# A change to a kernel

A Trainium2 kernel in raw Bass. Each change is traced through the code before it is run; then its result is given, and at the end why.

## The inputs

From the reference program:

~~~python
kernel_name = 'mk_cond_resid_d2_seqx_r2_80887e'
_drawn_inputs = setup_inputs
def setup_inputs(seed: int=0):
    np.random.seed(seed)
    _w = jnp.asarray
    def _rec_inputs():
        import jax
        import jax.numpy as jnp
        _rk = jax.random.key(seed)
        x = 0.5 + 0.2887 * jax.random.normal(jax.random.fold_in(_rk, 1), (2, 2048, 512), jnp.float32)
        _lenS = 2048 - jax.random.randint(jax.random.fold_in(_rk, 7), (2,), 0, max(1, 2048 // 4) + 1, jnp.int32)
        _lenS2 = 2048 - jax.random.randint(jax.random.fold_in(_rk, 8), (2,), 0, max(1, 2048 // 4) + 1, jnp.int32)
        condB_zX = jax.random.uniform(jax.random.fold_in(_rk, 11), (2,), jnp.float32, 0.0, 0.983423)
        condB_zY = jax.random.uniform(jax.random.fold_in(_rk, 12), (2,), jnp.float32, 0.0, 0.979075)
        condB_zR = jax.random.uniform(jax.random.fold_in(_rk, 13), (2,), jnp.float32, 0.0, 0.9968)
        itok_B_0_2 = jax.random.randint(jax.random.fold_in(_rk, 14), (2,), 0, 3, jnp.int32)
        return (x, condB_zX, condB_zY, condB_zR, itok_B_0_2)
    x, condB_zX, condB_zY, condB_zR, itok_B_0_2 = _rec_inputs()
    def _L0_cond_setup():
        import jax, jax.numpy as jnp
        import numpy as np
        key = jax.random.key(seed)
        k1, k2, k3, k4 = jax.random.split(key, 4)
        B, H, W = (64, 512, 512)
        return {'y': jax.random.uniform(k1, (B, H, W), dtype=jnp.float32), 'zX': jax.random.uniform(k2, (B, 1), dtype=jnp.float32), 'zY': jax.random.uniform(k3, (B, 1), dtype=jnp.float32), 'zR': jax.random.uniform(k4, (B, 1), dtype=jnp.float32), 'dx': 1, 'dy': 1}
    _L0_cond_all = _L0_cond_setup()
    _L0_cond_in = {k: v for k, v in _L0_cond_all.items() if k in ()}
    del _L0_cond_all
    def _L1_cond_setup():
        import jax, jax.numpy as jnp
        import numpy as np
        NEG_INF = -1e+30
        key = jax.random.key(seed)
        k1, k2, k3, k4, k5 = jax.random.split(key, 5)
        B, S, D, A = (16, 512, 512, 128)
        hidden = jax.random.normal(k1, (B, S, D), dtype=jnp.float32)
        W1 = jax.random.normal(k2, (D, A), dtype=jnp.float32) / np.sqrt(D)
        b1 = jax.random.normal(k3, (A,), dtype=jnp.float32) * 0.01
        v = jax.random.normal(k4, (A,), dtype=jnp.float32) / np.sqrt(A)
        prompt_type_ids = jax.random.randint(k5, (B,), 0, 3, dtype=jnp.int32)
        return {'hidden': hidden, 'W1': W1, 'b1': b1, 'v': v, 'prompt_type_ids': prompt_type_ids}
    _L1_cond_all = _L1_cond_setup()
    _L1_cond_in = {k: v for k, v in _L1_cond_all.items() if k in ('W1', 'b1', 'v')}
    del _L1_cond_all
    return {'x': x, 'condB_zX': condB_zX, 'condB_zY': condB_zY, 'condB_zR': condB_zR, 'itok_B_0_2': itok_B_0_2, 'L1_cond_W1': _L1_cond_in['W1'], 'L1_cond_b1': _L1_cond_in['b1'], 'L1_cond_v': _L1_cond_in['v']}
def setup_inputs(seed=0):
    import zlib
    import numpy as np
    out = dict(_drawn_inputs(seed))
    spreads = {}
    factors = {}
    for name, (base, spread) in spreads.items():
        noise = np.random.default_rng([zlib.crc32(name.encode()), seed]).standard_normal(out[name].shape)
        drawn = base * np.exp(spread * noise) if base else spread * noise
        out[name] = jnp.asarray(drawn.astype(out[name].dtype))
    for name, factor in factors.items():
        out[name] = (out[name] * factor).astype(out[name].dtype)
    return out
~~~

## The kernel

This version passes the check below. Parts that the changes do not touch are left out, as marked.

~~~python
from contextlib import ExitStack
import concourse.bass as bass
from concourse import mybir
NB = 2
S = 2048
D = 512
A = 128
P = 128
DC = D // P
R = P - 2
KG = 8
GB = 4
FULL = 2 * KG
REST = S - FULL * R
HALF = P // 2
PAIRS = NB * KG + 1
LAST = NB * FULL
TILES = LAST + 1
BIG = 1.0e30
V_MAX = 20.0
CLAMP = 80.0
XS = 4
OS = 6
SINGLE = 28
WHOLE = 5
TYPES = 3
HALVES = (slice(0, D // 2), slice(D // 2, D))
ORDER = (0, 2, 1, 3)
FIRST = 1
ASIDE = (3,) + tuple(range(5, 17))
def build(nc, x, zX, zY, zR, itok, W1, b1, v, out):
    f32, i32 = mybir.dt.float32, mybir.dt.int32
    ALU, ACT = mybir.AluOpType, mybir.ActivationFunctionType
    ctx = ExitStack()
    with ctx:
        def sb(name, shape, dt=f32):
            return ctx.enter_context(nc.sbuf_tensor(name, shape, dt))
        def pb(name, shape):
            return ctx.enter_context(nc.psum_tensor(name, shape, f32))
        def sem(name):
            return ctx.enter_context(nc.semaphore(name))
        X1 = sb("X1", [P, TILES, D])
        xin3 = sb("xin3", [P, XS * 2 * 3 * D])
        x3 = xin3[:, :].rearrange("p (s h q d) -> p s h q d", s=XS, h=2, q=3)
        xin = x3[:, :, :, 1, :]
        XT = sb("XT", [P, S])[:, :]
        lr = sb("lr", [P, 3, 2, D])
        sq = sb("sq", [P, 3, 2, D])
        x1T = sb("x1T", [P, 2, DC, GB * P])
        outs = sb("outs", [P, OS, D])
        hT = sb("hT", [A, GB * P])
        hTz = sb("hTz", [A, P])
        M4 = sb("M4", [P, 2, GB, P])
        Mz = sb("Mz", [P, P])
        ident = sb("ident", [P, P])
        offd = sb("offd", [P, P])
        tri = sb("tri", [P, 3, P])
        maskT = sb("maskT", [P, 2, P])
        triC = sb("triC", [P, P])
        onesC = sb("onesC", [P, 2, P])
        scl = sb("scl", [P, 2])
        nscl = sb("nscl", [P, 2])
        bia = sb("bia", [P, 2])
        W1s = sb("W1s", [P, DC, A])
        vb = sb("vb", [A, 2])
        vabs = sb("vabs", [A, 1])
        z = sb("z", [P, 3, 3])
        cdia = sb("cdia", [P, 3])
        off = sb("off", [P, 2])
        nzR = sb("nzR", [P, 3])
        one = sb("one", [P, 1])
        spare = sb("spare", [P, 1])
        cnti = sb("cnti", [P, FULL + 2], i32)
        cnt = sb("cnt", [P, FULL + 2])
        e = sb("e", [P, TILES])
        sc = sb("sc", [P, LAST])
        cs = sb("cs", [P, NB, FULL + 1])
        fac = sb("fac", [P, TILES])
        ti = sb("ti", [1, NB], i32)
        tfrow = sb("tfrow", [1, NB])
        tf = sb("tf", [P, NB])
        t = sb("t", [P, 3, NB])
        allow = sb("allow", [P, 3, NB])
        pen = sb("pen", [P, 3, NB])
        cslope = sb("cslope", [P, NB])
        cbase = sb("cbase", [P, NB])
        f = sb("f", [P, 2])
        fasti = sb("fasti", [P, 1], i32)
        srow = xin3[:, 4 * S:5 * S]
        w0 = xin3[:, 5 * S:6 * S]
# ... lines 91 to 96 left out
        ab = xin3[:, 0:4 * S].rearrange("p (q l) -> p q l", q=4)
        mF = sb("mF", [P, R + FULL * R])
        mB = sb("mB", [P, S + 1])
        nat = outs[:, 0:4, :].rearrange("p (h a) (k d) -> p h (a k) d", h=2, d=P)
        natm = outs[:, 4, 0:P]
        xps = pb("xps", [P, 2, D])
        tps = pb("tps", [P, 2, D])
        U = pb("U", [P, 2, D])
        hps = pb("hps", [P, D])
        sps = pb("sps", [P, D])
        LC, LN = 64, 128
        unit = hTz[0:1, :]
        zrows = XT[:, S // 2:S // 2 + 2 * P]
        zrow = zrows[0:1, 0:3 * NB].rearrange("o (q n) -> o q n", n=NB)
        rows = M4[0:1, 1, 0:2, :]
        zall, col = sps[:, 256:262], sps[:, 268:270]
        zwide = sps[:, 256:256 + 2 * P]
        total, tall = sps[:, 264:265], sps[:, 265:267]
        LT = 272
# ... lines 116 to 173 left out
        s_sc = sem("s_sc")
        s_M = sem("s_M")
        s_cs = sem("s_cs")
        s_tot = sem("s_tot")
        s_row = sem("s_row")
        s_L = sem("s_L")
        s_lc = sem("s_lc")
        s_Lz = sem("s_Lz")
        s_f = sem("s_f")
        s_c = sem("s_c")
        s_cz = sem("s_cz")
        s_cy = sem("s_cy")
        s_Uy = sem("s_Uy")
        s_U = sem("s_U")
        s_o = sem("s_o")
        s_store = [sem(f"s_store{k}") for k in range(OS // 2)]
        s_dve = sem("s_dve")
        s_dg = [sem(f"s_dg{n}") for n in range(NB)]
        s_arg = [sem(f"s_arg{n}") for n in range(NB)]
        s_exp = [sem(f"s_exp{n}") for n in range(NB)]
        s_nat = [sem(f"s_nat{n}") for n in range(NB)]
        s_gst = [sem(f"s_gst{n}") for n in range(NB)]
        block = ctx.enter_context(nc.Block())
        def tiles_of(p):
            return (2 * p,) if p == PAIRS - 1 else (2 * p, 2 * p + 1)
        def kind(p):
            return 2 if p == PAIRS - 1 else p % 2
        def turned_as(i):
            return (i + FIRST) % 2 if i < 2 else i
        def group(k):
            return tuple(range(GB * k, GB * k + GB))
        def in_order(j):
            return LAST if j == LAST else GB * (j // GB) + ORDER[j % GB]
        def place(i):
            k, b = divmod(i, GB)
            return b // 2, R * (2 * k + b % 2)
        def bank(j):
            if j in (LAST - 4, LAST - 3):
                return xps[:, j % 2, :]
            return U[:, j % 2, :]
        def scored(k):
            return sps[:, 0:GB] if k == 0 else hps[:, 0:GB]
        def carried(j):
            i = in_order(j)
            n, r = place(i)
            if r == R * (FULL - 1):
                return HALF * n, LAST
            return 0, i + 1 if i % 2 == 0 else i + GB - 1
        def aside(p):
            return sum(q <= p for q in ASIDE)
        def inside(p):
            return p + 1 - aside(p)
        def home(p):
            return U if p in (1, 3, 5) else xps
        def gone(p):
            return {1: 0, 2: 1, 3: 2, 4: 3, 5: 4, 6: 5}.get(p, p)
        def loads_of(p, h):
            if p == PAIRS - 1:
                return 8 if h == 0 else 0
            if p >= NB:
                return 1 if h == 0 else 0
            return 1
        def loaded(p, h):
            return 16 * sum(loads_of(q, h) for q in range(p % XS, p + 1, XS))
        def stored(q):
            return 16 * sum(1 for j in range(TILES) if j // 2 % 3 == q and (j >= SINGLE or j % 2 == 0)) + (16 if LAST // 2 % 3 == q else 0)
        @block.sync
        def _(sp):
            def load(p):
                to, done = xin[:, p % XS, :, :], s_x[p % XS]
                if p >= XS:
                    q = p - XS
                    sp.wait_ge(s_lr, q + 1)
                    sp.wait_ge(s_side, q + 2)
                    if q in ASIDE:
                        sp.wait_ge(s_ux, aside(q))
                        sp.wait_ge(s_ud, aside(q))
                    else:
                        sp.wait_ge(s_sq, inside(q))
                        sp.wait_ge(s_A, inside(q))
                if p == PAIRS - 1:
                    load_last()
                    return
                if p >= WHOLE:
                    n, r = place(2 * p)
                    rows_of_three = bass.AP(tensor=x.tensor, offset=(n * S + r - 2) * D, ap=[[D, P], [R * D, 2], [1, 3 * D]])
                    sp.dma_start(x3[:, p % XS, :, :, :].rearrange("p h q d -> p h (q d)"), rows_of_three).then_inc(done[0], 16)
                    return
                if p >= NB:
                    n, r = place(2 * p)
                    rows_of_one = bass.AP(tensor=x.tensor, offset=(n * S + r - 1) * D, ap=[[D, P], [R * D, 2], [1, D]])
                    sp.dma_start(to, rows_of_one).then_inc(done[0], 16)
                    return
                for h in (FIRST, 1 - FIRST):
                    if p == 0 and h != FIRST:
                        load_coefficients()
                    n, r = place(2 * p + h)
                    up = 2 if r == 0 else 0
                    sp.dma_start(to[up:P, h, :], x[n, r - 1 + up:r - 1 + P, :]).then_inc(done[h], 16)
            def load_coefficients():
                sp.wait_ge(s_zset, 1)
                sp.dma_start(zrow[:, 1, :], zY.rearrange("(o n) -> o n", o=1)).then_inc(s_small, 16)
                sp.dma_start(zrow[:, 2, :], zR.rearrange("(o n) -> o n", o=1)).then_inc(s_small, 16)
            def load_last():
                done = s_x[(PAIRS - 1) % XS][0]
                to = x3[:, (PAIRS - 1) % XS, 0, :, :]
                for n in range(NB):
                    at = HALF * n
                    for q in range(3):
                        up = REST + 1 if q < 2 else REST
                        sp.dma_start(to[at:at + up, q, :], x[n, S - REST - 2 + q:S - REST - 2 + q + up, :]).then_inc(done, 16)
                    sp.dma_start(to[at + REST:at + REST + 1, 2, :], x[n, S - 2:S - 1, :]).then_inc(done, 16)
            def load_near():
                p = 3
                n, r = place(2 * p)
                for q in (0, 2):
                    rows_of_two = bass.AP(tensor=x.tensor, offset=(n * S + r - 2 + q) * D, ap=[[D, P], [R * D, 2], [1, D]])
                    sp.dma_start(x3[:, p, :, q, :], rows_of_two).then_inc(s_near, 16)
            def store(j):
                n, r = place(in_order(j))
                sp.wait_ge(s_o, j + 2)
                both = out[:, r:r + R, :].rearrange("n r d -> r n d")
                sp.dma_start(both, outs[1:R + 1, j % OS:j % OS + 2, :]).then_inc(s_store[j // 2 % 3], 16)
            def store_single(j):
                src, done = outs[:, j % OS, :], s_store[j // 2 % 3]
                sp.wait_ge(s_o, TILES + 1 if j == LAST else j + 1)
                if j == LAST:
                    sp.dma_start(out[0, S - REST:S, :], src[1:REST + 1, :]).then_inc(done, 16)
                else:
                    n, r = place(in_order(j))
                    sp.dma_start(out[n, r:r + R, :], src[1:R + 1, :]).then_inc(done, 16)
            load(0)
            load(1)
            load(2)
            load(3)
            sp.dma_start(W1s[:, :, :], W1.rearrange("(c p) a -> p c a", p=P)).then_inc(s_w, 16)
            load_near()
            for p in range(4, 2 * XS - 1):
                load(p)
            for k in range(KG):
                j = GB * (k - 1)
                for h in range(2):
# ... lines 316 to 318 left out
                    if k >= 1:
                        store(j + 2 * h)
            for j in range(SINGLE, TILES):
                store_single(j)
            for q in range(OS // 2):
                sp.wait_ge(s_store[q], stored(q))
            sp.wait_ge(s_touch, 32)
        def x_there(eng, p, h):
            if loads_of(p, h) > 0:
                eng.wait_ge(s_x[p % XS][h], loaded(p, h))
            if p < NB and h == 0:
                eng.wait_ge(s_edge, 32)
        @block.scalar
        def _(act):
# ... lines 333 to 342 left out
            def sides(p, hs):
                act_to, act_from = lr[:, p % 3, hs, 0:D:D - 1], xin[:, p % XS, hs, 1:D - 1:D - 3]
                nc.scalar.activation(act_to, act_from, ACT.Copy, scale=2.0).then_inc(s_side, 1)
            def squared_first():
                act.wait_ge(s_off, 1)
                nc.scalar.activation(cdia[:, 0:2], off[:, :], ACT.Identity, bias=one[:, 0:1]).then_inc(s_dia, 1)
                for h, s_done in ((FIRST, s_sq0), (1 - FIRST, s_sq)):
                    x_there(act, 0, h)
                    nc.scalar.activation(sq[:, 0, h, :], xin[:, 0, h, :], ACT.Square).then_inc(s_done, 1)
                    sides(0, slice(h, h + 1))
            def squared(p):
                w = len(tiles_of(p))
                for h in range(w):
                    x_there(act, p, h)
                if p >= 3:
                    act.wait_ge(s_ev, p - 2)
                nc.scalar.activation(sq[:, p % 3, 0:w, :], xin[:, p % XS, 0:w, :], ACT.Square).then_inc(s_sq, 1)
                sides(p, slice(0, w))
            def factor_of_x(p):
                n, w = kind(p), len(tiles_of(p))
                for h in range(w):
                    x_there(act, p, h)
                act.wait_ge(s_ev, gone(p))
                if n == 2:
                    act.wait_ge(s_cz2, 4)
                else:
                    act.wait_ge(s_tri, 2)
                nc.scalar.activation(home(p)[:, 0:w, :], xin[:, p % XS, 0:w, :], ACT.Identity,
                                     bias=cdia[:, n:n + 1], scale=nzR[:, n:n + 1]).then_inc(s_u, 1)
                sides(p, slice(0, w))
            def keep_x1T(i):
                k = i // GB
                b = i - GB * k
                act.wait_ge(s_T, turned_as(i) + 1)
                if k >= 2:
                    act.wait_ge(s_h, k)
                nc.scalar.activation(x1T[:, k % 2, :, b * P:(b + 1) * P],
                                     tps[:, i % 2, :].rearrange("p (c t) -> p c t", c=DC), ACT.Copy).then_inc(s_xT, 1)
            def tanh(k):
                act.wait_ge(s_h, k + 2)
                if k >= 1:
                    act.wait_ge(s_s, k)
                if k == 0:
                    act.wait_ge(s_vb, 1)
                nc.scalar.activation(hT[:, :], hps[:, :], ACT.Tanh, bias=vb[:, 1:2]).then_inc(s_hT, 1)
            def tanh_last():
                act.wait_ge(s_hz, 1)
                nc.scalar.activation(hTz[:, :], xps[:, 0, 0:P], ACT.Tanh, bias=vb[:, 1:2]).then_inc(s_hzT, 1)
            def exp(k):
                i = GB * k
                act.wait_ge(s_s, k + 1)
                if k == 0:
                    act.wait_ge(s_bia, 2)
                nc.scalar.activation(e[:, i:i + GB], scored(k), ACT.Exp,
                                     bias=bia[:, 0:1], scale=scl[:, 0:1]).then_inc(s_e, 1)
            def keep_scores(k):
                i = GB * k
                act.wait_ge(s_s, k + 1)
                nc.scalar.activation(sc[:, i:i + GB], scored(k), ACT.Copy).then_inc(s_sc, 1)
            def exp_last():
                act.wait_ge(s_s, KG + 1)
                nc.scalar.activation(e[:, LAST:TILES], sps[:, LAST:TILES], ACT.Exp,
                                     bias=bia[:, 1:2], scale=scl[:, 1:2]).then_inc(s_e, 1)
            def weights(k, which=range(GB)):
                act.wait_ge(s_e, k + 1)
                if k >= 2:
                    act.wait_ge(s_U, GB * (k - 1))
                if k == 0:
                    act.wait_ge(s_msk, 2)
                for m in which:
                    i = in_order(GB * k + m)
                    nc.scalar.activation(M4[:, k % 2, i - GB * k, :], maskT[:, 0, :], ACT.Copy, scale=e[:, i:i + 1]).then_inc(s_M, 1)
            def weights_last():
                act.wait_ge(s_e, KG + 1)
                nc.scalar.activation(Mz[:, :], maskT[:, 1, :], ACT.Copy, scale=e[:, LAST:TILES]).then_inc(s_M, 1)
            def total_as_row(k):
                i = GB * k
                act.wait_ge(s_tot, k + 1)
                act.wait_ge(s_M, GB * k + GB)
                nc.scalar.activation(e[0:1, i:i + GB], sps[0:1, LT + i:LT + i + GB], ACT.Copy).then_inc(s_row, 1)
            def counted(k):
                act.wait_ge(s_L, k + 1)
                for h in range(2):
                    i = GB * k + h
                    nc.scalar.activation(sps[:, LN + i:LN + i + 3:2], sps[:, LC + i:LC + i + 3:2], ACT.Copy,
                                         scale=cnt[:, 2 * k + h:2 * k + h + 1]).then_inc(s_lc, 1)
            def carry(j):
                at, to = carried(j)
                act.wait_ge(s_U, j + 1)
                act.wait_ge(s_T, to + 1)
                nc.scalar.activation(X1[at:at + 1, to, :], bank(j)[0:1, :], ACT.Copy).then_inc(s_cz, 1)
            def carry_last():
                at, to = carried(LAST - 1)
                act.wait_ge(s_U, LAST)
                act.wait_ge(s_T, to + 1)
                for cols in HALVES:
                    nc.scalar.activation(X1[at:at + 1, to, cols], bank(LAST - 1)[0:1, cols], ACT.Copy).then_inc(s_cy, 1)
            def columns():
                act.wait_ge(s_col, 1)
                nc.scalar.activation(vb[:, :], col, ACT.Copy).then_inc(s_vb, 1)
                nc.scalar.activation(vabs[:, :], col[:, 0:1], ACT.Abs).then_inc(s_vabs, 1)
                act.wait_ge(s_ti, 16)
                nc.scalar.activation(tfrow[:, :], ti[:, :], ACT.Copy).then_inc(s_tf, 1)
            def masks():
                act.wait_ge(s_sel, 1)
                other = maskT[0:HALF, 1, HALF:P]
                nc.scalar.activation(other, other, ACT.Copy, scale=0.0).then_inc(s_mk, 1)
                act.wait_ge(s_mk, 1)
                nc.scalar.activation(triC[:, :], maskT[:, 1, :], ACT.Copy).then_inc(s_mk, 1)
                act.wait_ge(s_mk, 2)
                for to in (triC[0:1, 1:P], triC[HALF:HALF + 1, HALF + 1:P]):
                    nc.scalar.activation(to, to, ACT.Copy, scale=0.0).then_inc(s_mk, 1)
                nc.scalar.activation(maskT[:, 0, 0:1], scl[:, 0:1], ACT.Copy).then_inc(s_mk, 1)
                act.wait_ge(s_mk, 5)
                nc.scalar.activation(maskT[0:1, 0, 0:1], one[0:1, 0:1], ACT.Copy).then_inc(s_msk, 1)
            def first_carries():
                for n in range(NB):
                    i = 2 * n
                    act.wait_ge(s_T, turned_as(i) + 1)
                    nc.scalar.activation(X1[0:1, i, :], one[0:1, 0:1].to_broadcast([1, D]), ACT.Copy, scale=0.0).then_inc(s_c, 1)
            def halves():
                act.wait_ge(s_tri, 2)
                each = zall.rearrange("p (q n) -> p q n", n=NB)
                for n in range(NB):
                    half = slice(HALF * n, HALF * (n + 1))
                    nc.scalar.activation(z[half, :, 2:3], each[half, :, n:n + 1], ACT.Copy).then_inc(s_zlast, 1)
            def halves_taken():
                act.wait_ge(s_zlast, 2)
                to = cdia[:, 2:3]
                nc.scalar.activation(nzR[:, 2:3], z[:, 2, 2:3], ACT.Copy, scale=-1.0).then_inc(s_cz2, 1)
                nc.scalar.activation(to, z[:, 0, 2:3], ACT.Identity, bias=one[:, 0:1], scale=-2.0).then_inc(s_cz2, 1)
                act.wait_ge(s_cz2, 2)
                nc.scalar.activation(spare[:, :], z[:, 1, 2:3], ACT.Identity, bias=to, scale=-2.0).then_inc(s_cz2, 1)
                act.wait_ge(s_cz2, 3)
                nc.scalar.activation(to, z[:, 2, 2:3], ACT.Identity, bias=spare[:, 0:1], scale=1.0).then_inc(s_cz2, 1)
            def biases():
                act.wait_ge(s_v1, 1)
                act.wait_ge(s_nscl, 1)
                for q in range(2):
                    nc.scalar.activation(bia[:, q:q + 1], total, ACT.Copy, scale=nscl[:, q:q + 1]).then_inc(s_bia, 1)
            squared_first()
            act.dma_start(ti[:, :], itok.rearrange("(o n) -> o n", o=1)).then_inc(s_ti, 16)
# ... lines 485 to 499 left out
            act.wait_ge(s_scl, 1)
            nc.scalar.activation(nscl[:, :], scl[:, :], ACT.Copy, scale=-1.0).then_inc(s_nscl, 1)
            for i in (4, 5):
                keep_x1T(i)
# ... lines 504 to 507 left out
                keep_x1T(i)
            exp(0)
            keep_scores(0)
            weights(0)
            factor_of_x(6)
            first_carries()
            for k in range(1, KG):
                j = GB * (k - 1)
                tanh(k)
                total_as_row(k - 1)
                if k + 1 < KG:
                    for i in group(k + 1)[0:2]:
                        keep_x1T(i)
                else:
                    keep_x1T(LAST)
                counted(k - 1)
                carry(j)
                if k == KG - 1:
                    tanh_last()
                carry(j + 1)
                if 2 <= k < KG - 1:
                    factor_of_x(2 * k + 4)
                exp(k)
                if k + 1 < KG:
                    keep_scores(k)
                    for i in group(k + 1)[2:4]:
                        keep_x1T(i)
                    carry(j + 2)
                    carry(j + 3)
                    if k == 4:
                        halves_taken()
                    if k > 1:
                        weights(k)
                    if 2 * k + 5 < PAIRS:
                        factor_of_x(2 * k + 5)
                    if k == 1:
                        weights(k)
                else:
                    exp_last()
                    weights(k, (0, 1))
                    carry(j + 2)
                    weights(k, (2,))
                    carry(j + 3)
                    weights(k, (3,))
                    total_as_row(k)
            weights_last()
            keep_scores(KG - 1)
            for j in range(GB * (KG - 1), LAST - 1):
                carry(j)
            carry_last()
            act.wait_ge(s_o, TILES + 1)
            act.dma_start(out[1, S - REST:S, :], outs[HALF + 1:HALF + REST + 1, LAST % OS, :]).then_inc(s_store[LAST // 2 % 3], 16)
            act.wait_ge(s_fast, 1)
            short = act.value_load(fasti[0:1, 0:1])
            with act.If(short == 0):
                for n in range(NB):
                    act.wait_ge(s_arg[n], 1)
                    nc.scalar.activation(ab[:, :, :], ab[:, :, :], ACT.Exp).then_inc(s_exp[n], 1)
                    for q, w in enumerate((w0, w1, w2)):
                        act.wait_ge(s_arg[n], 2)
                        nc.scalar.activation(w, w, ACT.Exp).then_inc(s_exp[n], 1)
                    for q in range(OS // 2):
                        act.wait_ge(s_store[q], stored(q))
                    for c in range(DC):
                        act.wait_ge(s_nat[n], c + 1)
                        cols = slice(c * P, (c + 1) * P)
                        where = out[n, 0:FULL * R, :].rearrange("(k h q) d -> q h k d", h=2, q=R)
                        for h in range(2):
                            act.dma_start(where[:, h, :, cols], nat[1:R + 1, h, :, :]).then_inc(s_gst[n], 16)
# ... lines 577 to 582 left out
        def _(pool):
            seq = [0]
            def link(ins):
                seq[0] += 1
                ins.then_inc(s_pool, 1)
                pool.wait_ge(s_pool, seq[0])
            def left_right_first():
                src, to = xin[:, 0, :, :], lr[:, 0, :, :]
                for h, s_done in ((FIRST, s_lr0), (1 - FIRST, s_lr)):
                    x_there(pool, 0, h)
                    pool.tensor_tensor(to[:, h, 1:D - 1], src[:, h, 0:D - 2], src[:, h, 2:D], ALU.add).then_inc(s_done, 1)
            def left_right(p):
                w = len(tiles_of(p))
                src, to = xin[:, p % XS, 0:w, :], lr[:, p % 3, 0:w, :]
                for h in range(w):
                    x_there(pool, p, h)
                if p >= 3:
                    pool.wait_ge(s_ev, p - 2)
                pool.tensor_tensor(to[:, :, 1:D - 1], src[:, :, 0:D - 2], src[:, :, 2:D], ALU.add).then_inc(s_lr, 1)
            def left_right_second():
                src, to = xin[:, 1, :, :], lr[:, 1, :, :]
                for h in (FIRST, 1 - FIRST):
                    x_there(pool, 1, h)
                    last = pool.tensor_tensor(to[:, h, 1:D - 1], src[:, h, 0:D - 2], src[:, h, 2:D], ALU.add)
                last.then_inc(s_lr, 1)
            def above_below(p):
                w = len(tiles_of(p))
                if p < WHOLE:
                    pool.wait_ge(s_near, 32)
                else:
                    x_there(pool, p, 0)
                pool.wait_ge(s_ev, p - 2)
                pool.tensor_tensor(sq[:, p % 3, 0:w, :], x3[:, p % XS, 0:w, 0, :], x3[:, p % XS, 0:w, 2, :], ALU.add).then_inc(s_ud, 1)
            def local(p):
                left_right(p)
                if p in ASIDE:
                    above_below(p)
# ... lines 620 to 622 left out
            pool.wait_ge(s_set, 1)
            link(pool.affine_select(out=ident[:, :], in_=ident[:, :], compare_op=ALU.not_equal, fill=1.0, base=0,
                                    pattern=[[-1, P]], channel_multiplier=1))
            pool.wait_ge(s_set, 2)
# ... lines 627 to 633 left out
            link(pool.memset(scl[0:1, 0:1], 0.0))
            link(pool.iota(cnti[:, 0:FULL], pattern=[[R, FULL]], base=0, channel_multiplier=1))
            link(pool.iota(cnti[:, FULL:FULL + 2], pattern=[[-HALF, 2]], base=FULL * R, channel_multiplier=1))
            pool.nop().then_inc(s_pat, 1)
            def selected():
                pool.wait_ge(s_set, 3)
                for q in range(2):
                    link(pool.affine_select(out=maskT[:, q, :], in_=maskT[:, q, :], compare_op=ALU.is_ge, fill=0.0, base=0,
                                            pattern=[[1, P]], channel_multiplier=-1))
                pool.nop().then_inc(s_sel, 1)
            def sums(k):
                for h in range(2):
                    pool.wait_ge(s_e, k + 1)
                    pool.wait_ge(s_cs, 2 * k + h + 1)
                    q = 2 * k + h
                    pool.tensor_tensor(cs[:, :, q + 1], cs[:, :, q], e[:, GB * k + h:GB * k + h + 3:2], ALU.add).then_inc(s_cs, 1)
            left_right_first()
            selected()
            left_right_second()
            for p in range(2, 5):
                local(p)
            local(5)
            left_right(6)
            sums(0)
            above_below(6)
            for k in range(1, KG):
                if 2 * k + 5 < PAIRS:
                    local(2 * k + 5)
                sums(k)
                if 2 * k + 6 < PAIRS:
                    local(2 * k + 6)
        @block.vector
        def _(dve):
            vec = nc.vector
            def chain(s):
                seq = [0]
                def link(ins):
                    seq[0] += 1
                    ins.then_inc(s, 1)
                    dve.wait_ge(s, seq[0])
                return link
            link = chain(s_dve)
            glink = [chain(s) for s in s_dg]
            def settings():
                vec.memset(zrows, 0.0).then_inc(s_zset, 1)
                vec.memset(ident[:, :], 0.0).then_inc(s_set, 1)
                vec.memset(offd[:, :], 0.0).then_inc(s_set, 1)
                vec.memset(maskT[:, :, :], 1.0).then_inc(s_set, 1)
                link(vec.memset(scl[:, 1:2], 0.0))
                for n in range(NB):
                    link(vec.memset(scl[HALF * n:HALF * n + REST, 1:2], 1.0))
                    link(vec.memset(scl[HALF * n:HALF * n + 1, 1:2], 0.0))
                    link(vec.memset(scl[HALF * n + REST:HALF * n + REST + 1, 1:2], 1.0))
                link(vec.memset(onesC[:, :, :], 0.0))
                vec.memset(cs[:, :, 0:1], 0.0).then_inc(s_cs, 1)
            def counts():
                dve.wait_ge(s_pat, 1)
                vec.nop().then_inc(s_scl, 1)
                for q, (a, b) in enumerate(((1, HALF), (HALF + 1, P))):
                    link(vec.tensor_copy(onesC[:, q, a:b], scl[:, 0:1].to_broadcast([P, b - a])))
                link(vec.tensor_copy(cnt[:, :], cnti[:, :]))
                link(vec.tensor_copy(cnt[HALF:P, FULL:FULL + 1], cnt[HALF:P, FULL + 1:FULL + 2]))
                vec.memset(cnt[0:1, :], 1.0).then_inc(s_msk, 1)
            def constants():
                dve.wait_ge(s_zall, 1)
                vec.tensor_copy(z[:, :, 0:2], zall.rearrange("p (q n) -> p q n", n=NB)).then_inc(s_z, 1)
                dve.wait_ge(s_z, 1)
                link(vec.scalar_tensor_tensor(out=off[:, :], in0=zall[:, 0:2], scalar=-2.0, in1=z[:, 2, 0:2], op0=ALU.mult, op1=ALU.add))
                vec.scalar_tensor_tensor(out=off[:, :], in0=zall[:, 2:4], scalar=-2.0, in1=off[:, :],
                                         op0=ALU.mult, op1=ALU.add).then_inc(s_off, 1)
                dve.wait_ge(s_off, 1)
                dve.wait_ge(s_con, 1)
            def tridiagonal(n):
                by = U[:, 0, n * P:(n + 1) * P]
                if n == 0:
                    link(vec.scalar_tensor_tensor(out=by, in0=ident[:, :], scalar=off[:, n:n + 1], in1=ident[:, :],
                                                  op0=ALU.mult, op1=ALU.add))
                else:
                    dve.wait_ge(s_dia, 1)
                    link(vec.tensor_scalar(by, ident[:, :], cdia[:, n:n + 1], None, ALU.mult))
                vec.scalar_tensor_tensor(out=tri[:, n, :], in0=offd[:, :], scalar=z[:, 1, n:n + 1], in1=by,
                                         op0=ALU.mult, op1=ALU.add).then_inc(s_tri, 1)
            def evict_first():
                for h, s_in, s_two, s_sum, s_part, s_done in ((FIRST, s_A0, s_sq0, s_lr0, s_sqd0, s_ev0),
                                                              (1 - FIRST, s_A, s_sq, s_lr, s_sqd, s_ev)):
                    dve.wait_ge(s_in, 1)
                    dve.wait_ge(s_two, 1)
                    vec.scalar_tensor_tensor(out=xps[:, h, :], in0=sq[:, 0, h, :], scalar=nzR[:, 0:1], in1=xps[:, h, :],
                                             op0=ALU.mult, op1=ALU.add).then_inc(s_part, 1)
                    dve.wait_ge(s_part, 1)
                    dve.wait_ge(s_sum, 1)
                    dve.wait_ge(s_side, turned_as(h) + 1)
                    vec.scalar_tensor_tensor(out=X1[:, h, :], in0=lr[:, 0, h, :], scalar=z[:, 0, 0:1], in1=xps[:, h, :],
                                             op0=ALU.mult, op1=ALU.add).then_inc(s_done, 1)
            def evict_begin(p):
                w, n, to = len(tiles_of(p)), kind(p), home(p)[:, 0:len(tiles_of(p)), :]
                dve.wait_ge(s_u, aside(p))
                if n == 2:
                    dve.wait_ge(s_cz2, 4)
                vec.tensor_tensor(to, to, xin[:, p % XS, 0:w, :], ALU.mult).then_inc(s_ux, 1)
                m = aside(p)
                dve.wait_ge(s_ux, m)
                dve.wait_ge(s_ud, m)
                vec.scalar_tensor_tensor(out=to, in0=sq[:, p % 3, 0:w, :], scalar=z[:, 1, n:n + 1], in1=to,
                                         op0=ALU.mult, op1=ALU.add).then_inc(s_vert, 1)
# ... lines 739 to 756 left out
            def decision():
                dve.wait_ge(s_v1, 1)
                dve.wait_ge(s_ty, 1)
                vec.tensor_copy(tf[:, :], tall).then_inc(s_tok, 1)
                link(vec.tensor_scalar(f[:, 0:1], tall[:, 0:1], 0.0, None, ALU.is_equal))
                link(vec.tensor_scalar(f[:, 1:2], tall[:, 1:2], 0.0, f[:, 0:1], ALU.is_equal, ALU.mult))
                vec.tensor_scalar(fasti[:, :], total, V_MAX, f[:, 1:2], ALU.is_le, ALU.mult).then_inc(s_fast, 1)
# ... lines 764 to 776 left out
            def factors(k):
                i = GB * k
                if k == KG - 1:
                    dve.wait_ge(s_L, KG)
                    count = cnt[:, 2 * k:2 * k + 2].rearrange("p (o h) -> p o h", o=1).to_broadcast([P, NB, 2])
                    vec.tensor_tensor(sps[:, LN + i:LN + i + GB].rearrange("p (n h) -> p n h", n=NB),
                                      sps[:, LC + i:LC + i + GB].rearrange("p (n h) -> p n h", n=NB), count, ALU.mult).then_inc(s_lc, 2)
                dve.wait_ge(s_lc, 2 * k + 2)
                vec.reciprocal(fac[:, i:i + GB], sps[:, LN + i:LN + i + GB]).then_inc(s_f, 1)
            def factors_last():
                dve.wait_ge(s_Lz, 1)
                vec.tensor_tensor(sps[:, LN + LAST:LN + TILES], sps[:, LC + LAST:LC + TILES], cnt[:, FULL:FULL + 1], ALU.mult).then_inc(s_lc, 1)
                dve.wait_ge(s_lc, 2 * KG + 1)
                vec.reciprocal(fac[:, LAST:TILES], sps[:, LN + LAST:LN + TILES]).then_inc(s_f, 1)
            def output(j):
                i = in_order(j)
                dve.wait_ge(s_U, j + 1)
                dve.wait_ge(s_f, j // GB + 1)
                if j >= OS:
                    dve.wait_ge(s_store[j // 2 % 3], 16 * (j // OS))
                if j < LAST - 1:
                    dve.wait_ge(s_cz, j + 1)
                else:
                    dve.wait_ge(s_cy, 2)
                vec.scalar_tensor_tensor(out=outs[:, j % OS, :], in0=bank(j), scalar=fac[:, i:i + 1], in1=X1[:, i, :],
                                         op0=ALU.mult, op1=ALU.add).then_inc(s_o, 1)
            def output_last():
                to = outs[:, LAST % OS, :]
                dve.wait_ge(s_f, KG + 1)
                dve.wait_ge(s_store[LAST // 2 % 3], 16 * (LAST // OS))
                for h, cols in enumerate(HALVES):
                    dve.wait_ge(s_Uy, h + 1)
                    vec.scalar_tensor_tensor(out=to[:, cols], in0=tps[:, h, 0:D // 2], scalar=fac[:, LAST:TILES], in1=X1[:, LAST, cols],
                                             op0=ALU.mult, op1=ALU.add).then_inc(s_o, 1)
            def middle(j):
                output(j)
                output(j + 1)
            def ending():
                factors(KG - 2)
                middle(GB * (KG - 2))
                middle(GB * (KG - 2) + 2)
                factors(KG - 1)
                for j in range(GB * (KG - 1), LAST):
                    output(j)
                factors_last()
                output_last()
            settings()
            constants()
            tridiagonal(0)
            link(vec.tensor_scalar(nzR[:, 0:2], zall[:, 4:6], -1.0, None, ALU.mult))
            counts()
            tridiagonal(1)
# ... lines 829 to 844 left out
            def general(n):
# ... lines 846 to 864 left out
                def score_columns(h):
                    lk(vec.tensor_copy(wide, col[:, :, 2 * n + h:2 * n + h + 1].to_broadcast([P, KG, P])))
                    return wide
# ... lines 868 to 905 left out
                for q in range(OS // 2):
                    dve.wait_ge(s_store[q], stored(q))
                tiles = X1[:, 0:LAST, :].rearrange("p (k b) d -> p k b d", b=GB)
                for c in range(DC):
# ... lines 910 to 951 left out
        def _(pe):
            mm = nc.tensor.matmul
            def stencil_first():
                pe.wait_ge(s_tri, 1)
                for h, s_done in ((FIRST, s_A0), (1 - FIRST, s_A)):
                    x_there(pe, 0, h)
                    mm(xps[:, h, :], tri[:, 0, :], xin[:, 0, h, :], start=True, stop=True).then_inc(s_done, 1)
            def stencil(p):
                n = kind(p)
                pe.wait_ge(s_tri, max(n + 1, 2))
                if gone(p) >= 1:
                    pe.wait_ge(s_ev, gone(p))
                for h in (range(len(tiles_of(p))) if p != 1 else (FIRST, 1 - FIRST)):
                    x_there(pe, p, h)
                    last = mm(home(p)[:, h, :], tri[:, n, :], xin[:, p % XS, h, :], start=True, stop=True)
                last.then_inc(s_A, 1)
            def turn(i):
                if i == FIRST:
                    pe.wait_ge(s_ev0, 1)
                else:
                    pe.wait_ge(s_ev, i // 2 + 1)
                if i >= 2:
                    pe.wait_ge(s_xT, turned_as(i - 2) + 1)
                for c in range(DC):
                    last = nc.tensor.transpose(tps[:, i % 2, c * P:(c + 1) * P], X1[:, i, c * P:(c + 1) * P], ident[:, :])
                last.then_inc(s_T, 1)
            def w1_product(k, part=slice(0, GB * P)):
                pe.wait_ge(s_xT, GB * k + part.stop // P)
                if k >= 2:
                    pe.wait_ge(s_sc, k)
                elif k == 1:
                    pe.wait_ge(s_hT, 1)
                else:
                    pe.wait_ge(s_w, 16)
                for c in range(DC):
                    last = mm(hps[:, part], W1s[:, c, :], x1T[:, k % 2, c, part], start=(c == 0), stop=(c == DC - 1))
                last.then_inc(s_h, 1)
            def w1_last():
                pe.wait_ge(s_xT, TILES)
                pe.wait_ge(s_ev, PAIRS)
                for c in range(DC):
                    last = mm(xps[:, 0, 0:P], W1s[:, c, :], x1T[:, KG % 2, c, 0:P], start=(c == 0), stop=(c == DC - 1))
                last.then_inc(s_hz, 1)
            def scores(k):
                pe.wait_ge(s_hT, k + 1)
                for b in range(GB):
                    last = mm(scored(k)[:, b:b + 1], hT[:, b * P:(b + 1) * P], vb[:, 0:1], start=True, stop=True)
                last.then_inc(s_s, 1)
            def scores_last():
                pe.wait_ge(s_hzT, 1)
                pe.wait_ge(s_f, KG - 1)
                pe.wait_ge(s_fast, 1)
                mm(sps[:, LAST:TILES], hTz[:, :], vb[:, 0:1], start=True, stop=True).then_inc(s_s, 1)
            def totals(k):
                i = GB * k
# ... lines 1007 to 1009 left out
                if k >= 1:
                    pe.wait_ge(s_f, k)
                else:
                    pe.wait_ge(s_msk, 2)
                    pe.wait_ge(s_sc, 1)
                if k == KG - 2:
                    pe.wait_ge(s_fast, 1)
                mm(sps[0:1, LT + i:LT + i + GB], scl[:, 0:1], cs[:, :, 2 * k:2 * k + 2], start=True, stop=True).then_inc(s_tot, 1)
            def lengths(k):
                i = GB * k
                to = sps[:, LC + i:LC + i + GB]
                pe.wait_ge(s_row, k + 1)
                if k == TYPES:
                    pe.wait_ge(s_tf, 1)
                    mm(tall, unit, tfrow[:, :], start=True, stop=True).then_inc(s_ty, 1)
                mm(to, maskT[:, 0, :], e[:, i:i + GB], start=True, stop=True).then_inc(s_L, 1)
            def lengths_last():
                to = sps[:, LC + LAST:LC + TILES]
                pe.wait_ge(s_cs, 2 * KG + 1)
                pe.wait_ge(s_f, KG)
                mm(to, triC[:, :], e[:, LAST:TILES], start=True, stop=False)
                mm(to, onesC[:, 0, :], cs[:, 0, FULL:FULL + 1], start=False, stop=False)
                mm(to, onesC[:, 1, :], cs[:, 1, FULL:FULL + 1], start=False, stop=True).then_inc(s_Lz, 1)
            def pooled(j):
                i, k = in_order(j), j // GB
                pe.wait_ge(s_M, j + 1)
                if j >= 2:
                    pe.wait_ge(s_cz, j - 1)
                else:
                    pe.wait_ge(s_c, j + 1)
                    pe.wait_ge(s_ev, 6)
                if j >= LAST - 2:
                    pe.wait_ge(s_o, j - 3)
                elif j >= LAST - 4:
                    pe.wait_ge(s_hzT, 1)
                elif j >= 2:
                    pe.wait_ge(s_o, j - 1)
                mm(bank(j), M4[:, k % 2, i - GB * k, :], X1[:, i, :], start=True, stop=True).then_inc(s_U, 1)
            def pooled_last():
                pe.wait_ge(s_M, TILES)
                pe.wait_ge(s_cz, LAST - 1)
                for h, cols in enumerate(HALVES):
                    pe.wait_ge(s_cy, h + 1)
                    mm(tps[:, h, 0:D // 2], Mz[:, :], X1[:, LAST, cols], start=True, stop=True).then_inc(s_Uy, 1)
            def warm(*widths):
                for w in widths:
                    mm(hps[:, 0:w], one[:, 0:1].to_broadcast([P, P]), one[:, 0:1].to_broadcast([P, w]), start=True, stop=True)
            pe.wait_ge(s_one, 1)
            warm(512)
            pe.wait_ge(s_one, 2)
            pe.wait_ge(s_small, 48)
            mm(zwide, hTz[:, :], zrows, start=True, stop=True).then_inc(s_zall, 1)
# ... lines 1062 to 1112 left out
_INS = ["x", "condB_zX", "condB_zY", "condB_zR", "itok_B_0_2", "L1_cond_W1", "L1_cond_b1", "L1_cond_v"]
def kernel(**inputs):
# ... lines 1115 to 1119 left out
    for name in _INS:
        a = np.ascontiguousarray(inputs[name])
        arrays[f"in_{name}"] = a
        args.append(nc.dram_tensor(f"in_{name}", a.shape, mybir.dt.from_np(a.dtype), kind="ExternalInput").ap())
    out = nc.dram_tensor("out", (NB, S, D), mybir.dt.float32, kind="ExternalOutput").ap()
# ... lines 1125 to 1128 left out
~~~

## The check

Each version is built for the chip and then run in the instruction-level simulator with its race detector on. The run must end, and the outputs must be finite and agree with the reference within bounds. A version can fail by a data race, a semaphore race, a deadlock, NaN or inf, wrong values, a read of memory that it has not written, or a refusal by the build. The simulator fills memory that was never written with NaN and refuses most reads of bytes that still belong to an earlier tile.

## Change 1, to the kernel above

~~~diff
--- before.py
+++ after.py
@@ -72,6 +72,9 @@
         spare = sb("spare", [P, 1])
         cnti = sb("cnti", [P, FULL + 2], i32)
         cnt = sb("cnt", [P, FULL + 2])
+        cnt0 = sb("cnt0", [P, FULL])
+        length = sb("length", [P, 1])
+        diag = sb("diag", [P, P])
         e = sb("e", [P, TILES])
         sc = sb("sc", [P, LAST])
         cs = sb("cs", [P, NB, FULL + 1])
@@ -186,6 +189,9 @@
         s_Uy = sem("s_Uy")
         s_U = sem("s_U")
         s_o = sem("s_o")
+        s_len = sem("s_len")
+        s_diag = sem("s_diag")
+        s_oa = sem("s_oa")
         s_store = [sem(f"s_store{k}") for k in range(OS // 2)]
         s_dve = sem("s_dve")
         s_dg = [sem(f"s_dg{n}") for n in range(NB)]
@@ -213,6 +219,12 @@
             return U[:, j % 2, :]
         def scored(k):
             return sps[:, 0:GB] if k == 0 else hps[:, 0:GB]
+        def scaled(j):
+            return j % GB == GB - 1 and 1 <= j // GB < KG - 2
+        def by_scalar(j):
+            return sum(scaled(q) for q in range(j + 1))
+        def by_vector(j):
+            return j + 1 - by_scalar(j)
         def carried(j):
             i = in_order(j)
             n, r = place(i)
@@ -291,12 +303,14 @@
                     sp.dma_start(x3[:, p, :, q, :], rows_of_two).then_inc(s_near, 16)
             def store(j):
                 n, r = place(in_order(j))
-                sp.wait_ge(s_o, j + 2)
+                sp.wait_ge(s_o, by_vector(j + 1))
+                if by_scalar(j + 1) > 0:
+                    sp.wait_ge(s_oa, by_scalar(j + 1))
                 both = out[:, r:r + R, :].rearrange("n r d -> r n d")
                 sp.dma_start(both, outs[1:R + 1, j % OS:j % OS + 2, :]).then_inc(s_store[j // 2 % 3], 16)
             def store_single(j):
                 src, done = outs[:, j % OS, :], s_store[j // 2 % 3]
-                sp.wait_ge(s_o, TILES + 1 if j == LAST else j + 1)
+                sp.wait_ge(s_o, by_vector(LAST) + 1 if j == LAST else by_vector(j))
                 if j == LAST:
                     sp.dma_start(out[0, S - REST:S, :], src[1:REST + 1, :]).then_inc(done, 16)
                 else:
@@ -426,6 +440,20 @@
                     i = GB * k + h
                     nc.scalar.activation(sps[:, LN + i:LN + i + 3:2], sps[:, LC + i:LC + i + 3:2], ACT.Copy,
                                          scale=cnt[:, 2 * k + h:2 * k + h + 1]).then_inc(s_lc, 1)
+            def last_length(k):
+                i = GB * k + GB - 1
+                act.wait_ge(s_L, k + 1)
+                if k >= 2:
+                    act.wait_ge(s_diag, k - 1)
+                nc.scalar.activation(length[:, :], sps[:, LC + i:LC + i + 1], ACT.Copy,
+                                     scale=cnt0[:, 2 * k + 1:2 * k + 2]).then_inc(s_len, 1)
+            def output_scaled(j):
+                i = in_order(j)
+                act.wait_ge(s_U, j + 1)
+                act.wait_ge(s_f, j // GB + 1)
+                if j >= OS:
+                    act.wait_ge(s_store[j // 2 % 3], 16 * (j // OS))
+                nc.scalar.activation(outs[:, j % OS, :], bank(j), ACT.Copy, scale=fac[:, i:i + 1]).then_inc(s_oa, 1)
             def carry(j):
                 at, to = carried(j)
                 act.wait_ge(s_U, j + 1)
@@ -520,6 +548,8 @@
                         keep_x1T(i)
                 else:
                     keep_x1T(LAST)
+                if scaled(j + 3):
+                    last_length(k - 1)
                 counted(k - 1)
                 carry(j)
                 if k == KG - 1:
@@ -534,6 +564,8 @@
                         keep_x1T(i)
                     carry(j + 2)
                     carry(j + 3)
+                    if scaled(j + 3):
+                        output_scaled(j + 3)
                     if k == 4:
                         halves_taken()
                     if k > 1:
@@ -555,7 +587,7 @@
             for j in range(GB * (KG - 1), LAST - 1):
                 carry(j)
             carry_last()
-            act.wait_ge(s_o, TILES + 1)
+            act.wait_ge(s_o, by_vector(LAST) + 1)
             act.dma_start(out[1, S - REST:S, :], outs[HALF + 1:HALF + REST + 1, LAST % OS, :]).then_inc(s_store[LAST // 2 % 3], 16)
             act.wait_ge(s_fast, 1)
             short = act.value_load(fasti[0:1, 0:1])
@@ -647,6 +679,12 @@
                     pool.wait_ge(s_cs, 2 * k + h + 1)
                     q = 2 * k + h
                     pool.tensor_tensor(cs[:, :, q + 1], cs[:, :, q], e[:, GB * k + h:GB * k + h + 3:2], ALU.add).then_inc(s_cs, 1)
+            def lengths_in(k):
+                to = M4[:, k % 2, GB - 1, :]
+                pool.wait_ge(s_M, GB * k + GB)
+                pool.wait_ge(s_len, k)
+                link(pool.tensor_scalar(diag[:, :], ident[:, :], length[:, 0:1], None, ALU.mult))
+                pool.tensor_tensor(to, to, diag[:, :], ALU.add).then_inc(s_diag, 1)
             left_right_first()
             selected()
             left_right_second()
@@ -659,6 +697,8 @@
             for k in range(1, KG):
                 if 2 * k + 5 < PAIRS:
                     local(2 * k + 5)
+                if scaled(GB * k - 1):
+                    lengths_in(k - 1)
                 sums(k)
                 if 2 * k + 6 < PAIRS:
                     local(2 * k + 6)
@@ -693,6 +733,8 @@
                     link(vec.tensor_copy(onesC[:, q, a:b], scl[:, 0:1].to_broadcast([P, b - a])))
                 link(vec.tensor_copy(cnt[:, :], cnti[:, :]))
                 link(vec.tensor_copy(cnt[HALF:P, FULL:FULL + 1], cnt[HALF:P, FULL + 1:FULL + 2]))
+                link(vec.tensor_copy(cnt0[:, :], cnt[:, 0:FULL]))
+                link(vec.memset(cnt0[0:1, :], 0.0))
                 vec.memset(cnt[0:1, :], 1.0).then_inc(s_msk, 1)
             def constants():
                 dve.wait_ge(s_zall, 1)
@@ -810,7 +852,8 @@
                                              op0=ALU.mult, op1=ALU.add).then_inc(s_o, 1)
             def middle(j):
                 output(j)
-                output(j + 1)
+                if not scaled(j + 1):
+                    output(j + 1)
             def ending():
                 factors(KG - 2)
                 middle(GB * (KG - 2))
@@ -1038,12 +1081,16 @@
                 else:
                     pe.wait_ge(s_c, j + 1)
                     pe.wait_ge(s_ev, 6)
+                if scaled(j):
+                    pe.wait_ge(s_diag, by_scalar(j))
                 if j >= LAST - 2:
-                    pe.wait_ge(s_o, j - 3)
+                    pe.wait_ge(s_o, by_vector(j - 4))
                 elif j >= LAST - 4:
                     pe.wait_ge(s_hzT, 1)
+                elif j >= 2 and scaled(j - 2):
+                    pe.wait_ge(s_oa, by_scalar(j - 2))
                 elif j >= 2:
-                    pe.wait_ge(s_o, j - 1)
+                    pe.wait_ge(s_o, by_vector(j - 2))
                 mm(bank(j), M4[:, k % 2, i - GB * k, :], X1[:, i, :], start=True, stop=True).then_inc(s_U, 1)
             def pooled_last():
                 pe.wait_ge(s_M, TILES)
~~~

### Trace

1. Hunks in order.
- `cnt0` [P,16], `length` [P,1] and `diag` [P,P] are new SBUF tensors.
- `s_len`, `s_diag` and `s_oa` are new semaphores.
- `scaled`, `by_scalar` and `by_vector` are new counting helpers.
- `store`, `store_single` and the final ScalarE wait get recounted `s_o` values, and `store` gains an `s_oa` wait.
- `last_length` reads `sps` and writes `length`. `output_scaled` reads `bank(j)` and writes `outs`.
- Calls are inserted before `counted` and after `carry(j + 3)`.
- GpSimd gains `lengths_in`, which writes `diag` and changes `M4[:, k % 2, 3, :]`.
- `counts` fills `cnt0`. `middle` skips scaled tiles.
- `pooled` waits on `s_diag`, `s_oa` and recounted `s_o`.

2. Which tiles move? `scaled(j)` needs j%4 == 3 and 1 <= j//4 < 6, so j = 7, 11, 15, 19, 23. VectorE keeps 27 of the 32 full tiles, plus two halves: 29 increments of `s_o`. `by_vector(LAST)+1` is 33-5+1 = 29, which agrees. `store_single(28)` waits for 24 = 29-5, and vector outputs through 28 number 24.

3. Is space sufficient? The large tensors: X1 67584, xin3 49152, XT 8192, lr and sq 24576, x1T 16384, outs 12288, hT 2048, hTz 512, M4 4096, the square masks from Mz to onesC 5632, W1s 2048, mF 8568, mB 8196. These make 209276 bytes, and the small printed ones add about 908, giving 210184. The change adds 64+4+512 = 580, so 210764. The Trainium skill's SBUF page gives about 208 KiB usable, 212992 bytes. About 2.2 KB remains for rounding. Lines 91 to 96 are left out, and the total rests on the printed allocations.

4. Does the algebra hold? Output needs pooled*fac + X1, with fac = 1/(LC*cnt). For j = 4k+3, `in_order` gives i = 4k+3, M4 block 3, matching `GB - 1`. `counted` with h = 1 scales column i0+3 by `cnt[:, 2k+1]`; `last_length` uses `cnt0[:, 2k+1]` on `LC + i`, the same column. `diag` holds length[p] at (p,p), so the product adds LC*cnt*X1[p], and the factor brings back X1[p]. Rows 1 to 126 are stored, and their counts are positive.

5. Does the diagonal spoil the carry? `carry` copies `bank(j)[0:1, :]`, made by M4 column 0. Only diag[0,0] touches that column. `vec.memset(cnt0[0:1, :], 0.0)` makes length[0] = LC[0]*0 = 0, so the carried row is unchanged. Row 0 of `cnt` stays 1 for `fac`.

6. Is `cnt0` complete and ordered? The copy of `cnt` is linked, then the row memset is linked, and only then does `memset(cnt[0:1])` raise `s_msk`. ScalarE passed `act.wait_ge(s_msk, 2)` in `weights(0)`, before `last_length(1)`. The linked copy also ends before row 0 of `cnt` changes.

7. `last_length` and the PSUM bank. Trip k = 2 runs `last_length(1)`: it waits `s_L` 2, reads column 64+7 and raises `s_len` to 1. `counted(1)` follows on the same engine, and its `s_lc` gates `factors(1)`, whose `s_f` gates `totals(2)`. The read therefore lies ahead of those next users of the bank. `lengths(2)` waits on a later `s_row`. `decision` reads the bank on VectorE; its call site is left out, so its relation to `last_length(3)` is not printed.

8. Can the `length` and `diag` buffers be overwritten early? `last_length(k)` for k >= 2 waits `s_diag` k-1: values 1 to 4 for k = 2 to 5. `s_diag` follows the linked read of `length`. The next write of `diag` waits `s_len` k, which came after `s_diag` k-1, so the previous add has finished reading. Between the multiply and the add, `link` waits for completion.

9. `M4`. `lengths_in(k)` waits `s_M` 4k+4, after ScalarE wrote block 3. `pooled(4k+3)` waits `s_diag` = `by_scalar(j)` = k: for 7 it is 1, for 15 it is 3, for 23 it is 5. `weights(k+2)` waits `s_U` 4(k+1), which includes that product. Both GpSimd operations use SBUF only, so the PSUM prohibition is respected; `length[:, 0:1]` is a per-partition scalar.

10. Could there be a cycle? GpSimd trip 2 does `local(9)`, then `lengths_in(1)`, then `sums(2)`. `lengths_in(1)` needs `s_len` 1, issued by ScalarE before `exp(2)`, so it does not wait on `sums(2)`. `local(2k+5)` needs `s_ev` 2k+3; ScalarE's `keep_x1T(4k+4)` in the same trip already needs pair 2k+2 evicted. `lengths(1)` is already required by `output(4)`, hence before `pooled(6)` could start, hence ahead of `pooled(7)` on the PE. No cycle forms. At trip k = 6, `local(17)` is skipped and `lengths_in(5)` stands first.

11. Does `output_scaled` wait for something that needs it? For 7 it needs `s_U` 8, `s_f` 2 and `s_store[0]` 16. `carry(7)` already needed `pooled(7)`, which waits for `output(5)`, itself after `factors(1)`. `store(0)` is from trip 1. For 19: slot 1, `s_store[0]` >= 48, meaning stores 0, 6, 12; `pooled(19)` already required output 17. For 23: slot 5, stores 4, 10, 16. No later ScalarE instruction gates these on the printed lines. Lines 316 to 318 hold the loads between the stores and are left out.

12. PSUM reuse. `pooled(9)` waits `s_oa` 1, and `pooled(25)` waits 5. `pooled(8)` waits `by_vector(6)` = 7; `pooled(10)` waits 8, meaning 0 to 6 and 8. `pooled(30)` waits `by_vector(26)` = 22, so output 26 is done. ScalarE reads odd banks while VectorE reads an even one at those tiles, and `carry(j+3)` precedes on the same queue.

13. Output slots. `store(6)` waits `s_o` 7 and `s_oa` 1; `store(8)` waits 9 and 1; `store(26)` waits 23 and 5. VectorE's `output(13)`, next in slot 1, waits `s_store[0]` 32, which includes `store(6)`. `s_o` and `s_oa` each keep one computing producer.

14. Do the left-out VectorE lines 829 to 844 count correctly? `middle` skips 7, 11, 15, 19 and 23 when called on even j. Its calls for middle groups are not printed; nothing printed contradicts them.

15. Weighing: no fault follows from the printed lines. The riskiest new access is the read-modify-write of `M4` between ScalarE and PE, closed by `pool.wait_ge(s_M, GB * k + GB)` and `pe.wait_ge(s_diag, by_scalar(j))`. The remaining risk is in space and in left-out order. The forecast is a pass.

Verdict before the run: it passes the check (chance of passing: 86 in 100).

### Result

The version passed the check.

## Why change 1 passed

A near version failed with a data race:

~~~text
PsumBankConflict: PSUM bank conflict (core 0): DVE READ(sps) and the earlier Activation READ(sps) both use PSUM bank 7, partitions 0-31, and nothing orders them: the earlier instruction is Activation instruction #85 and engine DVE is only synchronized with Activation instructions through #84.
Prior Instruction I-359 : ACT Activation out=[dt.float32@length_set:[[1, 128], [1, 1]]] in=[dt.float32@sps_set+71:[[512, 128], [1, 1]], 0, dt.float32@cnt0_set+3:[[16, 128], [1, 1]], 0] func=ActivationFunctionType.Copy  update:S[s_len]++1
[cut]
~~~

From that version to this one:

~~~diff
--- before.py
+++ after.py
@@ -443,4 +443,5 @@
             def last_length(k):
                 i = GB * k + GB - 1
+                act.wait_ge(s_L, k + 1)
                 if k >= 2:
                     act.wait_ge(s_diag, k - 1)
@@ -548,7 +549,7 @@
                 else:
                     keep_x1T(LAST)
-                counted(k - 1)
                 if scaled(j + 3):
                     last_length(k - 1)
+                counted(k - 1)
                 carry(j)
                 if k == KG - 1:
~~~

The easiest place to break was the new ScalarE read of `sps` in `last_length`. VectorE also reads that bank: `factors` takes `sps[:, LN + i:LN + i + GB]`, and the Trainium skill's PSUM page counts read against read by two engines on one bank and quadrant as a collision.

The line order keeps it right: `last_length(k - 1)` stands before `counted(k - 1)`. VectorE's `factors` waits `dve.wait_ge(s_lc, 2 * k + 2)`, and the `s_lc` increments come from `counted`'s activations, which stand behind `last_length` on the same ScalarE queue. Reaching that count therefore covers the earlier read too. Nothing on VectorE waits for `s_len`.

In the near version `counted(k - 1)` came first. Its increments released VectorE while the `length` read was still unordered. The message shows that: the prior access is the activation writing `length_set` from `sps_set+71` (64+7, so k = 1), Activation instruction #85, and VectorE was synchronized only through #84, which fits the last activation of `counted`. The VectorE read is likely the reciprocal in `factors(1)`; its instruction is cut from the message.

The added `act.wait_ge(s_L, k + 1)` is needed because `last_length` no longer stands behind the same wait in `counted`.

On a chip. No chip run of this version is shown, and a pass in the simulator leaves that open.

The trace in hindsight. The forecast was right. Step 7 decided it: `counted(1)` "follows on the same engine, and its `s_lc` gates `factors(1)`", which is the order the near version lacked.

Recounted: five scaled tiles, 27 + 2 = 29 increments of `s_o`, 210184 + 580 = 210764 bytes, and `s_store[0]` at 48 for tile 19.

Step 15 named the `M4` update as the riskiest access; the near failure lay in the bank read of step 7 instead.

Steps 3, 7, 11 and 14 rested partly on left-out lines. The pass settles the space and, for the simulator, the `decision` order and the calls of `middle`.

To carry over. When a new PSUM read is added on one engine, check that it is, or stands before, the compute instruction or drain whose increment releases the other engine onto that bank and quadrant, or that it waits for that engine's access, even when both only read; a semaphore raised by an earlier instruction does not cover it.
